# A change to a kernel

A Trainium2 kernel in raw Bass. Each change is traced through the code before it is run; then its result is given, and at the end why.

## The inputs

The reference program's inputs, by name, type and shape:

~~~text
x: float32 [32, 128, 512]
ctx_512: float32 [32, 128, 128]
g_xattn: float32 [1]
g_ffn: float32 [1]
L0_ffn_Wg1: float32 [8, 512]
L0_ffn_Wg2: float32 [8, 8]
L0_ffn_Wup: float32 [8, 256, 512]
L0_ffn_bup: float32 [8, 256]
L0_ffn_Wdown: float32 [8, 512, 256]
L0_ffn_bdown: float32 [8, 512]
~~~

## The kernel

This version passes the check below. Parts that the changes do not touch are left out, as marked.

~~~python
import concourse.bass as bass
from concourse import mybir
from contextlib import ExitStack
F32 = mybir.dt.float32
F32R = mybir.dt.float32r
BF16 = mybir.dt.bfloat16
I32 = mybir.dt.int32
U32 = mybir.dt.uint32
ALU = mybir.AluOpType
ACT = mybir.ActivationFunctionType
X_AXIS = mybir.AxisListType.X
P = 128
B, S, D = 32, 128, 512
KV, G, HD = 8, 4, 16
H = KV * G
E, HE = 8, 256
DC, HC = D // P, HE // P
# ... lines 18 to 42 stand in the diff
def wait(eng, sem, value):
    if not isinstance(value, int) or value > 0:
        eng.wait_ge(sem, value)
def pipeline(eng, step, steps, first, last, unroll):
    for s in range(first):
        step(s, s % unroll)
    with eng.Fori(0, (last - first) // unroll) as i:
        for u in range(unroll):
            step(i * unroll + (first + u), (first + u) % unroll)
# ... lines 52 to 68 stand in the diff
        def sb(name, shape, dt, stack=top):
            return stack.enter_context(nc.sbuf_tensor(name, shape, dt))
        def sem(name):
# ... lines 72 to 83 stand in the diff
        p12 = ExitStack()
# ... lines 85 to 105 stand in the diff
        c_in = [sb(f"c_in{i}", [P, P], F32, p1) for i in range(2)]
        q_perm = sb("q_perm", [P, D], F32, p1)
        q_t = [sb(f"q_t{i}", [P, D], F32, p1) for i in range(RING)]
# ... lines 109 to 111 left out
        slot_i = [sb(f"slot_i{i}", [P, 2], I32, p1) for i in range(RING)]
# ... lines 113 to 115 left out
        z_t = sb("z_t", [P, D], F32, p1)
# ... lines 117 to 123 left out
        before = sb("before", [P, P], BF16, p1)
# ... lines 125 to 146 left out
        pos = sb("pos", [P, E], F32, p1)
# ... lines 148 to 154 left out
        y1 = [sb(f"y1_{i}", [P, D], F32, p23) for i in range(YRING)]
        y2 = [sb(f"y2_{i}", [P, D], F32, p23) for i in range(YRING)]
        coef = [sb(f"coef{i}", [P, B], F32, p23) for i in range(2)]
        rows_all = sb("rows_all", [P, 2 * B], I32, p23)
# ... lines 159 to 165 left out
        y_sb = [sb(f"y_sb{i}", [P, D], F32, p2) for i in range(2)]
        egap = sb("egap", [P, B], F32, p2)
        p2.close()
# ... lines 169 to 177 stand in the diff
        bank_q, bank_a, bank_b, bank_c = (top.enter_context(nc.psum_tensor(f"bank_{n}", [P, 512], F32)) for n in "qabc")
        bank = [s_ps[:, 0:512], s_ps[:, 512:1024], st_ps[:, 0:512], st_ps[:, 512:1024],
                bank_q[:, :], bank_a[:, :], bank_b[:, :], bank_c[:, :]]
        const_ready = sem("const_ready")
# ... lines 182 to 203 left out
        rank_done, pos_done, run_done, slot_done, sloti_done, slotall_done = (
            sem(n) for n in ("rank_done", "pos_done", "run_done", "slot_done", "sloti_done", "slotall_done"))
# ... lines 206 to 213 stand in the diff
            sem(n) for n in ("ft_done", "zh_done", "zl_done", "up_done", "u_done", "tanh_done", "h_done"))
        ht_done, hh_done, hl_done, dn_done, y_done = (sem(n) for n in ("ht_done", "hh_done", "hl_done", "dn_done", "y_done"))
        y_stored = [sem(f"y_stored{i}") for i in range(2)]
        held = [sem(f"held{i}") for i in range(1)]
        y1_loaded = [sem(f"y1_loaded{i}") for i in range(YRING)]
        y2_loaded = [sem(f"y2_loaded{i}") for i in range(YRING)]
# ... lines 220 to 228 stand in the diff
        block = top.enter_context(nc.Block())
        def ring2(b, p, per=16):
            return (b - p) * (per // 2) + per
# ... lines 232 to 234 left out
        def _(sp):
            def step(s, u):
# ... lines 237 to 244 left out
                if valid(b):
                    wait(sp, z_done, b - 1)
                    wait(sp, res_stored[p], ring2(b - 2, p))
                    sp.dma_start(x_res[p][:, :], x_d[bass.ds(b, 1), :, :].rearrange("a s d -> (a s) d")).then_inc(res_loaded[p], 16)
                b = s - O_LOAD
# ... lines 250 to 272 stand in the diff
            sp.wait_ge(v_done, B)
            sp.wait_ge(qt_done, B)
            sp.wait_ge(st_done[1], 2 * B)
            sp.wait_ge(pv_done, 2 * B)
            sp.dma_start(bup[:, :], bup_d.to_broadcast([P, E * HE])).then_inc(bup_loaded, 16)
            sp.dma_start(bdn[:, :], bdn_d.to_broadcast([P, E * D])).then_inc(bdn_loaded, 16)
            for p in range(2):
# ... lines 280 to 285 stand in the diff
                             ).then_inc(r_loaded[m % RRING], 16)
# ... lines 287 to 303 stand in the diff
                sp.dma_start(out_d[m:m + 1, :, :].rearrange("a s d -> (a s) d"), r_in[m % RRING][:, :]
# ... lines 305 to 324 stand in the diff
            def hold(i, n):
                wait(pool, held[i], n)
                g.tensor_tensor(tock[:, i:i + 1], tick[:, :], tick[:, :], ALU.mult).then_inc(held[i], 1)
            g.memset(ident_f[:, :], 0.0).then_inc(const_ready, 1)
            g.memset(ident_b[:, :], 0.0).then_inc(const_ready, 1)
            g.memset(before[:, :], 0.0).then_inc(const_ready, 1)
            g.memset(ones_b[:, :], 1.0).then_inc(const_ready, 1)
# ... lines 332 to 352 stand in the diff
            g.affine_select(out=before[:, :], in_=before[:, :], compare_op=ALU.is_ge, fill=1.0, base=0,
                            pattern=[[-1, P]], channel_multiplier=1).then_inc(const_ready, 1)
# ... lines 355 to 359 left out
            last = g.memset(v_aug[0][:, :].rearrange("p (k c) -> p k c", c=32)[:, :, HD:HD + 1], 1.0)
            for i in range(1, RING):
                last = g.memset(v_aug[i][:, :].rearrange("p (k c) -> p k c", c=32)[:, :, HD:HD + 1], 1.0)
            last.then_inc(const_ready, 1)
            def step(s, u):
# ... lines 365 to 381 left out
                if valid(b7):
                    pool.wait_ge(sloti_done, b7 + 1)
# ... lines 384 to 390 stand in the diff
                    wait(pool, n_done, b0)
# ... lines 392 to 431 stand in the diff
            a = nc.scalar
            act.dma_start(gates_raw[:, 0:1], gx_d.rearrange("(a n) -> a n", a=1).to_broadcast([P, 1])).then_inc(const_dma, 16)
            act.dma_start(gates_raw[:, 1:2], gf_d.rearrange("(a n) -> a n", a=1).to_broadcast([P, 1])).then_inc(const_dma, 16)
# ... lines 435 to 441 stand in the diff
                b1, p1_, r1 = s - O_NORM, (u - O_NORM) % 2, (u - O_NORM) % RING
                b3, p3_ = s - O_ST, (u - O_ST) % 2
                b4 = s - O_OUT
                b5 = s - O_GATE
# ... lines 446 to 487 left out
                    o_out(b4, 1)
# ... lines 489 to 508 stand in the diff
                t, p = s - 3, (u - 3) % 2
                if valid(t, TILES):
# ... lines 511 to 514 left out
                if valid(t, TILES):
                    act.wait_ge(ft_done, t + 1)
# ... lines 517 to 528 stand in the diff
                    act.wait_ge(u_done, t + 1)
# ... lines 530 to 537 left out
            tile_pipeline(act, tile_step)
# ... lines 539 to 545 stand in the diff
            v.tensor_scalar(parity[:, 0:1], parity[:, 1:2], -1.0, 1.0, ALU.mult, ALU.add).then_inc(parity_done, 1)
# ... lines 547 to 564 left out
            def step_of(ins):
                link[0] += 1
                ins.then_inc(tab_step, 1)
# ... lines 568 to 629 stand in the diff
                if n == 0:
                    dve.wait_ge(exp2_done, 1)
                    then(v.tensor_scalar(coef[0][:, :], egap[:, :], 1.0, None, ALU.add))
                if n == 1:
                    then(v.reciprocal(coef[0][:, :], coef[0][:, :]))
                if n == 2:
                    dve.wait_ge(gate_ready, 1)
                    then(v.tensor_scalar(coef[0][:, :], coef[0][:, :], gates[:, 1:2], None, ALU.mult))
                if n == 3:
                    v.tensor_tensor(coef[1][:, :], coef[0][:, :], egap[:, :], ALU.mult).then_inc(coef_step, 1)
            def step(s, u):
# ... lines 641 to 683 left out
                if valid(b5):
                    dve.wait_ge(o_stats, b5 + 1)
# ... lines 686 to 694 stand in the diff
                    dve.wait_ge(lg2_done, b6 + 1)
# ... lines 696 to 739 left out
                if valid(b6):
                    dve.wait_ge(idxf_done, b6 + 1)
                    v.tensor_scalar(m1[p6_][:, :], e_diff[:, 0:E], idxf[:, 0:1], None,
# ... lines 743 to 760 stand in the diff
                t, p = s - 3, (u - 3) % 2
                if valid(t, TILES):
# ... lines 763 to 789 left out
                if valid(t, TILES):
                    dve.wait_ge(tanh_done, t + 1)
# ... lines 792 to 811 stand in the diff
                                       ALU.mult, ALU.add).then_inc(late1, 1)
                dve.wait_ge(late1, i + 1)
                dve.wait_ge(y2_late_in[i], 16)
                v.scalar_tensor_tensor(r_late[i][:, :], y2_late[i][:, :], coef[1][:, m:m + 1], r_late[i][:, :],
                                       ALU.mult, ALU.add).then_inc(late2, 1)
# ... lines 817 to 823 stand in the diff
                b1, p1_ = s - O_NORM, (u - O_NORM) % 2
                b2, r2 = s - O_S, (u - O_S) % RING
                b3, p3_, r3 = s - O_ST, (u - O_ST) % 2, (u - O_ST) % RING
                b4, p4_, r4 = s - O_OUT, (u - O_OUT) % 2, (u - O_OUT) % RING
                b5, q5 = s - O_GATE, (u - O_GATE) % RING
                b6 = s - O_ROUTE
                b7, p7_ = s - O_SLOT, (u - O_SLOT) % 2
                ends = isinstance(s, int)
# ... lines 832 to 921 left out
                if valid(b1):
# ... lines 923 to 933 left out
                    for g_ in range(G):
                        last = t_.transpose(bank_q[:, P * g_:P * g_ + P], q_perm[:, P * g_:P * g_ + P], ident_f[:, :])
                    last.then_inc(qt_done, 1)
                scores(3)
                if valid(b5):
# ... lines 939 to 943 left out
                    for c in range(DC):
                        last = t_.transpose(bank_c[:, P * c:P * c + P], z[q5][:, P * c:P * c + P], ident_f[:, :])
                    last.then_inc(zt_done, 1)
# ... lines 947 to 960 stand in the diff
                t, p, r = s - 1, (u - 1) % 2, (u - 1) % RING
                if valid(t, TILES):
                    pe.wait_ge(tile_loaded[r], ring4(t, r, 16))
                    for c in range(DC):
                        last = t_.transpose(bank[p][:, P * c:P * c + P], z_s[r][:, P * c:P * c + P], ident_f[:, :])
                    last.then_inc(ft_done, 1)
                t, p = s - 3, (u - 3) % 2
                if valid(t, TILES):
                    pe.wait_ge(h_done, t + 1)
                    for c in range(HC):
                        last = t_.transpose(bank[4 + p][:, P * c:P * c + P], t_sb[p][:, P * c:P * c + P], ident_f[:, :])
# ... lines 972 to 1023 left out
~~~

## The check

Each version is built for the chip and then run in the instruction-level simulator with its race detector on. The run must end, and the outputs must be finite and agree with the reference within bounds. A version can fail by a data race, a semaphore race, a deadlock, NaN or inf, wrong values, a read of memory that it has not written, or a refusal by the build. The simulator fills memory that was never written with NaN and refuses most reads of bytes that still belong to an earlier tile.

## Change 1, to the kernel above

~~~diff
--- before.py
+++ after.py
@@ -18,25 +18,35 @@
 PAIRS = KV // 2
 ROWS32 = 2 * HD
 HALF = G * P
-NA = 21
-NB = B - NA
-SPLIT = ((0, NA), (NA, NB))
-REGION = tuple(P + n * S for _, n in SPLIT)
-NTILES = tuple(2 * n + E - 1 for _, n in SPLIT)
-TILE0 = (0, NTILES[0])
-TILES = sum(NTILES)
-ROWS = tuple(E * n for n in REGION)
+SEG = (11, 18, 25, 32)
+GAP = SEG[1] - SEG[0]
+STAGES = len(SEG) + 1
+KNOWN = STAGES - 1
+GROUPS = STAGES * E
+NM = SEG[-2]
+NL = B - NM
+REGION = B * S + P
+ROWS = E * REGION
+TILES = 2 * B + E - 1
+EARLY = 2 * SEG[0] - (E - 1)
+FROM = (0, EARLY, 2 * SEG[0], 2 * SEG[1], 2 * SEG[2])
+CHUNK = 7
+CHUNKS = -(-B // CHUNK)
+CAPMAX = SEG[2]
 WCHUNK = 512
 WCOLS = E * (DC * HE + HC * D)
 DOWN0 = E * DC * HE
 EPS = 1e-5
-TAB0 = 30
+TAB0 = 32
+LOOP1 = 28
 O_LOAD, O_NORM, O_S, O_ST, O_OUT, O_GATE, O_ROUTE, O_SLOT = range(8)
 STEPS = B + O_SLOT
 LOOP0 = 12
 YRING = 3
 RRING = 4
-MIX0 = NTILES[0] + 9
+MIX = ([37 + 13 * i // 10 for i in range(SEG[0])] + [52 + 2 * i for i in range(GAP)]
+       + [66 + 3 * i // 2 for i in range(GAP)])
+TSTEPS = TILES + 6
 RING = 4
 def valid(b, n=B):
     return not isinstance(b, int) or 0 <= b < n
@@ -52,17 +62,15 @@
     for s in range(last, steps):
         step(s, s % unroll)
 def tile_pipeline(eng, step):
-    for s in range(TILES + 4):
+    for s in range(TSTEPS):
         step(s, s % 16, s == 0)
-def split_at(b):
-    return isinstance(b, int) and b >= NA
-def part_of(t):
-    return 1 if isinstance(t, int) and t >= NTILES[0] else 0
 def mixed_at(s):
-    return [m for m in range(NA) if isinstance(s, int) and MIX0 + m * (TILES + 2 - MIX0) // (NA - 1) == s]
+    return [m for m in range(NM) if MIX[m] == s]
+def tiles_through(n):
+    return 2 * n + E - 1
 def block_kernel(nc, x_d, ctx_d, gx_d, gf_d, wg1_d, wg2_d, w_d, bup_d, bdn_d, out_d):
-    slots_d = [nc.dram_tensor(f"slots{i}", (ROWS[i], D), F32, kind="Internal").ap() for i in range(2)]
-    y_d = [nc.dram_tensor(f"expert_out{i}", (NTILES[i] * P, D), F32, kind="Internal").ap() for i in range(2)]
+    slots_d = nc.dram_tensor("slots", (ROWS, D), F32, kind="Internal").ap()
+    y_d = nc.dram_tensor("expert_out", (TILES * P, D), F32, kind="Internal").ap()
     x2_d = nc.dram_tensor("x2_scratch", (B, S, D), F32, kind="Internal").ap()
     top = ExitStack()
     with top:
@@ -72,12 +80,12 @@
             return top.enter_context(nc.semaphore(name))
         slot_all = sb("slot_all", [P, 2 * B], F32)
         gap_all = sb("gap_all", [P, B], F32)
-        run = [sb(f"run{i}", [P, E], F32) for i in range(2)]
-        ebase = [sb(f"ebase{i}", [P, E], F32) for i in range(2)]
+        filled = sb("filled", [P, (B + 1) * E], F32)
+        ends = sb("ends", [P, E], I32)
         tick = sb("tick", [P, 1], F32)
         tock = sb("tock", [P, 3], F32)
         ident_f = sb("ident_f", [P, P], F32)
-        iota_t = sb("iota_t", [P, NTILES[0]], F32)
+        iota_t = sb("iota_t", [P, TILES], F32)
         e_diff = sb("e_diff", [P, E * E], F32)
         gates = sb("gates", [P, 2], F32)
         gates_raw = sb("gates_raw", [P, 2], F32)
@@ -85,21 +93,19 @@
         w_hi = sb("w_hi", [P, WCOLS], F32R, p12)
         w_lo = sb("w_lo", [P, WCOLS], F32R, p12)
         z_s = [sb(f"z_s{i}", [P, D], F32, p12) for i in range(RING)]
-        count = sb("count", [P, E], F32, p12)
-        ntile = sb("ntile", [P, E], F32, p12)
-        tend = sb("tend", [P, E], F32, p12)
-        row0 = sb("row0", [P, E], F32, p12)
-        past = sb("past", [P, NTILES[0] * E], F32, p12)
-        pastw = sb("pastw", [P, NTILES[0] * E], F32, p12)
-        tile_e = sb("tile_e", [P, NTILES[0]], F32, p12)
-        tile_r = sb("tile_r", [P, NTILES[0]], F32, p12)
+        count = sb("count", [P, GROUPS], F32, p12)
+        cap = sb("cap", [P, GROUPS], F32, p12)
+        tend = sb("tend", [P, GROUPS], F32, p12)
+        row0 = sb("row0", [P, GROUPS], F32, p12)
+        drop = sb("drop", [P, GROUPS], F32, p12)
+        first_e = sb("first_e", [P, GROUPS], F32, p12)
+        past = sb("past", [P, 2 * CHUNK * GROUPS], F32, p12)
+        part_r = sb("part_r", [P, TILES], F32, p12)
+        tile_r = sb("tile_r", [P, TILES], F32, p12)
         tab_e = sb("tab_e", [P, TILES], I32, p12)
         tab_r = sb("tab_r", [P, TILES], I32, p12)
         upto = sb("upto", [P, E * E], F32, p12)
-        upton = sb("upton", [P, E * E], F32, p12)
-        live = sb("live", [P, NTILES[0]], F32, p12)
-        drop = sb("drop", [P, E + 1], F32, p12)
-        shift = sb("shift", [P, 2 * NA], F32, p12)
+        shift = sb("shift", [P, 2 * CHUNK], F32, p12)
         p1 = ExitStack()
         wst = sb("wst", [P, WCHUNK], F32, p1)
         x_in = [sb(f"x_in{i}", [P, D], F32, p1) for i in range(2)]
@@ -169,9 +175,9 @@
         p23.close()
         p12.close()
         p3 = ExitStack()
-        r_late = [sb(f"r_late{i}", [P, D], F32, p3) for i in range(NB)]
-        y1_late = [sb(f"y1_late{i}", [P, D], F32, p3) for i in range(NB)]
-        y2_late = [sb(f"y2_late{i}", [P, D], F32, p3) for i in range(NB)]
+        r_late = [sb(f"r_late{i}", [P, D], F32, p3) for i in range(NL)]
+        y1_late = [sb(f"y1_late{i}", [P, D], F32, p3) for i in range(NL)]
+        y2_late = [sb(f"y2_late{i}", [P, D], F32, p3) for i in range(NL)]
         p3.close()
         s_ps = top.enter_context(nc.psum_tensor("s_ps", [P, 2 * HALF], F32))
         st_ps = top.enter_context(nc.psum_tensor("st_ps", [P, 2 * HALF], F32))
@@ -206,8 +212,8 @@
         scattered = [sem(f"scattered{i}") for i in range(RING)]
         phase1_over = sem("phase1_over")
         bup_loaded, bdn_loaded, scatter_over = sem("bup_loaded"), sem("bdn_loaded"), sem("scatter_over")
-        tab_step, pads_done, exp2_done, coef_step, rows_done = (
-            sem(n) for n in ("tab_step", "pads_done", "exp2_done", "coef_step", "rows_done"))
+        tab_step, zero_done, ends_done, pads_done, exp2_done, coef_step, rows_done = (
+            sem(n) for n in ("tab_step", "zero_done", "ends_done", "pads_done", "exp2_done", "coef_step", "rows_done"))
         tab_done = [sem(f"tab_done{i}") for i in range(2)]
         tile_loaded = [sem(f"tile_loaded{i}") for i in range(RING)]
         ft_done, zh_done, zl_done, up_done, u_done, tanh_done, h_done = (
@@ -220,9 +226,9 @@
         r_loaded = [sem(f"r_loaded{i}") for i in range(RRING)]
         mix1, scaled, mix2 = sem("mix1"), sem("scaled"), sem("mix2")
         stored = [sem(f"stored{i}") for i in range(RRING)]
-        y1_late_in = [sem(f"y1_late_in{i}") for i in range(NB)]
-        y2_late_in = [sem(f"y2_late_in{i}") for i in range(NB)]
-        r_late_in = [sem(f"r_late_in{i}") for i in range(NB)]
+        y1_late_in = [sem(f"y1_late_in{i}") for i in range(NL)]
+        y2_late_in = [sem(f"y2_late_in{i}") for i in range(NL)]
+        r_late_in = [sem(f"r_late_in{i}") for i in range(NL)]
         late1, late2, late_out = sem("late1"), sem("late2"), sem("late_out")
         def expert_of(eng, t):
             return eng.value_load(tab_e[0:1, bass.ds(t, 1)], min_val=0, max_val=E - 1)
@@ -250,23 +256,17 @@
                 if valid(b):
                     wait(sp, w_lo_done, b)
                     sp.dma_start(wst[:, :], w_d[bass.ds(b, 1), :, :].rearrange("a p n -> (a p) n")).then_inc(w_loaded, 16)
-                if isinstance(s, int) and s == 2:
-                    sp.wait_ge(const_ready, 24)
-                    for i in range(2):
-                        sp.dma_start(slots_d[i].rearrange("(e r) d -> r e d", e=E)[0:P, :, :],
-                                     z_t[:, :].unsqueeze(1).to_broadcast([P, E, D])).then_inc(pads_done, 16)
                 b, p = s - O_GATE, (u - O_GATE) % 2
                 if valid(b):
                     sp.wait_ge(res_done, b + 1)
                     sp.dma_start(x2_d[bass.ds(b, 1), :, :].rearrange("a s d -> (a s) d"), x_res[p][:, :]).then_inc(res_stored[p], 16)
-            pipeline(sp, step, STEPS, LOOP0, NA + O_SLOT, RING)
-            sp.wait_ge(pads_done, 32)
-            for b in range(NA - RING, NA):
+            pipeline(sp, step, STEPS, LOOP0, LOOP1, RING)
+            for b in range(SEG[0] - RING, SEG[0]):
                 sp.wait_ge(scattered[b % RING], ring4(b, b % RING, 32))
             sp.wait_ge(tab_done[0], 1)
             for t in range(RING):
-                row = sp.value_load(tab_r[0:1, t:t + 1], min_val=0, max_val=ROWS[0] - P)
-                sp.dma_start(z_s[t][:, :], slots_d[0][bass.ds(row, P), :]).then_inc(tile_loaded[t], 16)
+                row = sp.value_load(tab_r[0:1, t:t + 1], min_val=0, max_val=ROWS - P)
+                sp.dma_start(z_s[t][:, :], slots_d[bass.ds(row, P), :]).then_inc(tile_loaded[t], 16)
             sp.wait_ge(w_lo_done, B)
             sp.wait_ge(n_done, B)
             sp.wait_ge(kt_done, B)
@@ -280,6 +280,11 @@
                 sp.wait_ge(res_stored[p], ring2(B - 2 + p, p))
             sp.drain().then_inc(phase1_over, 1)
             sp.wait_ge(phase1_over, 4)
+            sp.wait_ge(ends_done, 1)
+            sp.wait_ge(zero_done, 1)
+            for e in range(E):
+                row = sp.value_load(ends[0:1, e:e + 1], min_val=0, max_val=ROWS - P)
+                sp.dma_start(slots_d[bass.ds(row, P), :], y1[0][:, :]).then_inc(pads_done, 16)
             def load_residual(m):
                 wait(sp, stored[m % RRING], 16 * (m // RRING))
                 sp.dma_start(r_in[m % RRING][:, :], x2_d[m:m + 1, :, :].rearrange("a s d -> (a s) d")
@@ -287,17 +292,16 @@
             def tile_step(s, u, fresh):
                 t, p = s - 4, u % 2
                 if valid(t, TILES):
-                    part = part_of(t)
                     sp.wait_ge(y_done, t + 1)
-                    sp.dma_start(y_d[part][bass.ds((t - TILE0[part]) * P, P), :], y_sb[p][:, :]).then_inc(y_stored[p], 16)
-                if isinstance(s, int) and s >= 40 and s < 40 + RRING:
-                    if s == 40:
+                    sp.dma_start(y_d[t * P:(t + 1) * P, :], y_sb[p][:, :]).then_inc(y_stored[p], 16)
+                if MIX[0] - 8 <= s < MIX[0] - 8 + RRING:
+                    if s == MIX[0] - 8:
                         sp.wait_ge(scatter_over, 1)
-                    load_residual(s - 40)
+                    load_residual(s - (MIX[0] - 8))
                 for m in mixed_at(s - 3):
                     store_mixed(m)
                 for m in mixed_at(s - 4):
-                    if m + RRING < NA:
+                    if m + RRING < NM:
                         load_residual(m + RRING)
             def store_mixed(m):
                 sp.wait_ge(mix2, m + 1)
@@ -305,20 +309,20 @@
                              ).then_inc(stored[m % RRING], 16)
             tile_pipeline(sp, tile_step)
             sp.wait_ge(dn_done, TILES)
-            for i in range(NB):
-                sp.dma_start(r_late[i][:, :], x2_d[NA + i:NA + i + 1, :, :].rearrange("a s d -> (a s) d")
+            for i in range(NL):
+                sp.dma_start(r_late[i][:, :], x2_d[NM + i:NM + i + 1, :, :].rearrange("a s d -> (a s) d")
                              ).then_inc(r_late_in[i], 16)
-            for s in (TILES + 4, TILES + 5):
+            for s in range(TSTEPS, TSTEPS + 4):
                 for m in mixed_at(s - 3):
                     store_mixed(m)
-            for i in range(NB):
+            for i in range(NL):
                 sp.wait_ge(late2, i + 1)
-                sp.dma_start(out_d[NA + i:NA + i + 1, :, :].rearrange("a s d -> (a s) d"), r_late[i][:, :]
+                sp.dma_start(out_d[NM + i:NM + i + 1, :, :].rearrange("a s d -> (a s) d"), r_late[i][:, :]
                              ).then_inc(late_out, 16)
             for q in range(RRING):
-                last = NA - 1 - (NA - 1 - q) % RRING
+                last = NM - 1 - (NM - 1 - q) % RRING
                 sp.wait_ge(stored[q], 16 * (last // RRING + 1))
-            sp.wait_ge(late_out, 16 * NB)
+            sp.wait_ge(late_out, 16 * NL)
         @block.gpsimd
         def _(pool):
             g = nc.gpsimd
@@ -332,21 +336,17 @@
             g.memset(minus_half[:, :], -0.5).then_inc(const_ready, 1)
             g.memset(eps[:, :], EPS).then_inc(const_ready, 1)
             g.memset(tick[:, :], 1.0).then_inc(const_ready, 1)
-            g.memset(z_t[:, :], 0.0).then_inc(const_ready, 1)
             for i in range(RING):
                 g.memset(v_aug[i][:, :], 0.0).then_inc(const_ready, 1)
             g.memset(nm_parts[:, :], 0.0).then_inc(const_ready, 1)
             g.memset(tooth[:, :], 1.0).then_inc(const_ready, 1)
-            for i in range(2):
-                g.iota(ebase[i][:, :], [[REGION[i], E]], base=P, channel_multiplier=0,
-                       allow_small_or_imprecise_dtypes=True).then_inc(const_ready, 1)
-                g.iota(run[i][:, :], [[REGION[i], E]], base=P, channel_multiplier=0,
-                       allow_small_or_imprecise_dtypes=True).then_inc(const_ready, 1)
-            g.iota(iota_t[:, :], [[1, NTILES[0]]], base=0, channel_multiplier=0,
+            g.iota(filled[:, 0:E], [[REGION, E]], base=0, channel_multiplier=0,
+                   allow_small_or_imprecise_dtypes=True).then_inc(const_ready, 1)
+            g.iota(iota_t[:, :], [[1, TILES]], base=0, channel_multiplier=0,
                    allow_small_or_imprecise_dtypes=True).then_inc(const_ready, 1)
             g.iota(e_diff[:, :], [[-1, E], [1, E]], base=0, channel_multiplier=0,
                    allow_small_or_imprecise_dtypes=True).then_inc(const_ready, 1)
-            pool.wait_ge(const_ready, 20)
+            pool.wait_ge(const_ready, 16)
             for m in (ident_f, ident_b):
                 g.affine_select(out=m[:, :], in_=m[:, :], compare_op=ALU.not_equal, fill=1.0, base=0,
                                 pattern=[[-1, P]], channel_multiplier=1).then_inc(const_ready, 1)
@@ -384,7 +384,7 @@
                     hold(0, b7)
                     for j in range(2):
                         g.indirect_dma_start(
-                            out=slots_d[int(split_at(b7))], out_offset=bass.IndirectOffsetOnAxis(ap=slot_i[q7][:, j:j + 1], axis=0),
+                            out=slots_d, out_offset=bass.IndirectOffsetOnAxis(ap=slot_i[q7][:, j:j + 1], axis=0),
                             in_=z[q7][:, :], in_offset=None).then_inc(scattered[q7], 16)
                 if valid(b0):
                     pool.wait_ge(n_mv, b0 + 1)
@@ -392,40 +392,45 @@
                     g.tensor_tensor(ve_n[:, :], mv_n[:, 1:2], eps[:, :], ALU.add).then_inc(n_ve, 1)
                     pool.wait_ge(n_ve, b0 + 1)
                     g.tensor_tensor(rs_n[:, :], ve_n[:, :], minus_half[:, :], ALU.pow).then_inc(n_rs, 1)
-            pipeline(pool, step, STEPS, LOOP0, NA + O_SLOT, RING)
+            pipeline(pool, step, STEPS, LOOP0, LOOP1, RING)
             for q in range(RING):
                 pool.wait_ge(scattered[q], ring4(B - RING + q, q, 32))
             pool.drain().then_inc(scatter_over, 1)
-            pool.wait_ge(rows_done, 1)
-            for p in range(2):
-                last = NTILES[0] - 1 - (NTILES[0] - 1 - p) % 2
-                pool.wait_ge(y_stored[p], ring2(last, p))
-            def gather(m):
+            pool.wait_ge(phase1_over, 4)
+            g.memset(y1[0][:, :], 0.0).then_inc(zero_done, 1)
+            pool.wait_ge(pads_done, 16 * E)
+            def stored_through(n):
+                for p in range(2):
+                    pool.wait_ge(y_stored[p], ring2(n - 1 - (n - 1 - p) % 2, p))
+            def gather(m, n):
                 for j, (y, done, read) in enumerate(((y2, y2_loaded, mix1), (y1, y1_loaded, mix2))):
                     wait(pool, read, m - YRING + 1)
-                    g.indirect_dma_start(out=y[m % YRING][:, :], out_offset=None, in_=y_d[0],
+                    g.indirect_dma_start(out=y[m % YRING][:, :], out_offset=None,
+                                         in_=y_d[0:tiles_through(n) * P, :],
                                          in_offset=bass.IndirectOffsetOnAxis(
                                              ap=rows_all[:, 2 * m + 1 - j:2 * m + 2 - j], axis=0)
                                          ).then_inc(done[m % YRING], 16)
-            for m in range(NA + YRING - 1):
-                if m < NA:
-                    gather(m)
+            for m in range(NM + YRING - 1):
+                if m < NM:
+                    pool.wait_ge(rows_done, m // CHUNK + 1)
+                    n = next(x for x in SEG if m < x)
+                    if m == 0 or m in SEG:
+                        stored_through(tiles_through(n))
+                    gather(m, n)
                 n = m - YRING + 1
                 if n >= 0:
                     pool.wait_ge(r_loaded[n % RRING], 16 * (n // RRING + 1))
                     pool.wait_ge(mix1, n + 1)
                     g.tensor_tensor(r_in[n % RRING][:, :], r_in[n % RRING][:, :], y1[n % YRING][:, :],
                                     ALU.add).then_inc(mix2, 1)
-            pool.wait_ge(rows_done, 2)
+            pool.wait_ge(rows_done, CHUNKS)
             pool.wait_ge(dn_done, TILES)
-            for p in range(2):
-                last = TILES - 1 - (TILES - 1 - p) % 2
-                pool.wait_ge(y_stored[p], ring2(last, p))
-            for i in range(NB):
+            stored_through(TILES)
+            for i in range(NL):
                 for j, (y, done) in enumerate(((y1_late, y1_late_in), (y2_late, y2_late_in))):
-                    g.indirect_dma_start(out=y[i][:, :], out_offset=None, in_=y_d[1],
+                    g.indirect_dma_start(out=y[i][:, :], out_offset=None, in_=y_d,
                                          in_offset=bass.IndirectOffsetOnAxis(
-                                             ap=rows_all[:, 2 * (NA + i) + j:2 * (NA + i) + j + 1], axis=0)
+                                             ap=rows_all[:, 2 * (NM + i) + j:2 * (NM + i) + j + 1], axis=0)
                                          ).then_inc(done[i], 16)
         @block.scalar
         def _(act):
@@ -435,7 +440,7 @@
             act.dma_start(wg1[:, :], wg1_d).then_inc(const_dma, 16)
             act.dma_start(wg2[:, :], wg2_d).then_inc(const_dma, 16)
             act.wait_ge(const_dma, 64)
-            act.wait_ge(const_ready, 24)
+            act.wait_ge(const_ready, 20)
             a.activation(gates[:, :], gates_raw[:, :], ACT.Tanh).then_inc(gate_ready, 1)
             act.wait_ge(gate_ready, 1)
             def step(s, u):
@@ -489,20 +494,18 @@
                 if valid(b3):
                     exps(b3, 0, 1)
                 if valid(b5):
-                    if isinstance(b5, int) and b5 == 0:
-                        act.wait_ge(pads_done, 32)
                     act.wait_ge(zt_done, b5 + 1)
                     wait(act, lg1_done, b5)
                     a.activation(z_t[:, :], bank_c[:, :], ACT.Copy).then_inc(zt_copied, 1)
                 if valid(s):
                     act.wait_ge(w_loaded, 16 * (s + 1))
                     a.activation(w_hi[:, bass.ds(s * WCHUNK, WCHUNK)], wst[:, :], ACT.Copy).then_inc(w_hi_done, 1)
-            pipeline(act, step, STEPS, LOOP0, NA + O_SLOT, RING)
+            pipeline(act, step, STEPS, LOOP0, LOOP1, RING)
             act.wait_ge(gap_done, B)
             act.drain().then_inc(phase1_over, 1)
             act.wait_ge(phase1_over, 4)
             act.wait_ge(tab_done[0], 2)
-            for b in range(NA - RING, NA):
+            for b in range(SEG[0] - RING, SEG[0]):
                 act.wait_ge(scattered[b % RING], ring4(b, b % RING, 32))
             a.activation(egap[:, :], gap_all[:, :], ACT.Exp).then_inc(exp2_done, 1)
             def tile_step(s, u, fresh):
@@ -517,12 +520,13 @@
                     wait(act, up_done, t - 1)
                     a.activation(zh[p][:, :], bank[p][:, :], ACT.Copy).then_inc(zh_done, 1)
                     if t + RING < TILES:
-                        n, part = t + RING, part_of(t + RING)
-                        if n == NTILES[0]:
+                        n = t + RING
+                        if n == EARLY:
                             act.wait_ge(tab_done[1], 1)
                             act.wait_ge(scatter_over, 1)
-                        row = act.value_load(tab_r[0:1, n:n + 1], min_val=0, max_val=ROWS[part] - P)
-                        act.dma_start(z_s[n % RING][:, :], slots_d[part][bass.ds(row, P), :]
+                            act.wait_ge(pads_done, 16 * E)
+                        row = act.value_load(tab_r[0:1, n:n + 1], min_val=0, max_val=ROWS - P)
+                        act.dma_start(z_s[n % RING][:, :], slots_d[bass.ds(row, P), :]
                                       ).then_inc(tile_loaded[n % RING], 16)
                 t, p = s - 2, (u - 2) % 2
                 if valid(t, TILES):
@@ -539,7 +543,7 @@
         @block.vector
         def _(dve):
             v = nc.vector
-            dve.wait_ge(const_ready, 24)
+            dve.wait_ge(const_ready, 20)
             dve.wait_ge(parity_done, 2)
             v.tensor_reduce(parity[:, 1:2], tooth[:, :], X_AXIS, ALU.add).then_inc(parity_done, 1)
             dve.wait_ge(parity_done, 3)
@@ -568,62 +572,139 @@
             def then(ins):
                 step_of(ins)
                 dve.wait_ge(tab_step, link[0])
-            def tables(part, n):
-                first, nb = SPLIT[part]
-                nt, t0 = NTILES[part], TILE0[part]
-                cols = slice(2 * first, 2 * (first + nb))
-                ov = past[:, 0:E * nb].rearrange("p (e i) -> p e i", e=E)
-                un = upton[:, :].rearrange("p (e i) -> p e i", e=E)
-                pv_ = past[:, 0:nt * E].rearrange("p (t e) -> p t e", e=E)
-                pw_ = pastw[:, 0:nt * E].rearrange("p (t e) -> p t e", e=E)
-                bv = pastw[:, 0:2 * nb * E].rearrange("p (n e) -> p n e", e=E)
+            def groups(t, lo, hi):
+                return t[:, lo * E:hi * E].rearrange("p (j e) -> p j e", e=E)
+            def spread(n):
+                return filled[:, 0:E].unsqueeze(1).to_broadcast([P, n, E])
+            def tiles_of(lo, hi):
+                cells = past[:, 0:(hi - lo) * E * CAPMAX].rearrange("p (g i) -> p g i", i=CAPMAX)
+                then(v.scalar_tensor_tensor(
+                    cells, count[:, lo * E:hi * E].unsqueeze(2).to_broadcast([P, (hi - lo) * E, CAPMAX]), 1.0 / P,
+                    iota_t[:, 0:CAPMAX].unsqueeze(1).to_broadcast([P, (hi - lo) * E, CAPMAX]), ALU.mult, ALU.is_gt))
+                then(v.tensor_reduce(cap[:, lo * E:hi * E], cells, X_AXIS, ALU.add))
+            def ends_of(lo, hi):
+                cells = past[:, 0:(hi - lo) * E * E].rearrange("p (j e i) -> p j e i", e=E, i=E)
+                then(v.tensor_tensor(
+                    cells, upto[:, :].rearrange("p (e i) -> p e i", e=E).unsqueeze(1).to_broadcast([P, hi - lo, E, E]),
+                    groups(count, lo, hi).unsqueeze(2).to_broadcast([P, hi - lo, E, E]), ALU.mult))
+                return cells
+            def counted(n):
                 if n == 0:
-                    dve.wait_ge(run_done, first + nb)
-                    step_of(v.tensor_tensor(count[:, :], run[part][:, :], ebase[part][:, :], ALU.subtract))
-                    then(v.tensor_scalar(upto[:, :], e_diff[:, :], 0.0, None, ALU.is_le))
+                    dve.wait_ge(run_done, SEG[2])
+                    step_of(v.tensor_scalar(upto[:, :], e_diff[:, :], 0.0, None, ALU.is_le))
+                    step_of(v.scalar_tensor_tensor(count[:, 0:E], filled[:, SEG[0] * E:(SEG[0] + 1) * E], float(1 - P),
+                                                   filled[:, 0:E], ALU.add, ALU.subtract))
+                    then(v.tensor_tensor(
+                        groups(count, 1, KNOWN),
+                        filled[:, SEG[0] * E:(SEG[0] + 3 * GAP) * E].rearrange("p (j n) -> p j n", j=3)[:, :, 0:E],
+                        spread(3), ALU.subtract))
                 if n == 1:
-                    then(v.scalar_tensor_tensor(ov, count[:, :].unsqueeze(2).to_broadcast([P, E, nb]), 1.0 / P,
-                                                iota_t[:, 0:nb].unsqueeze(1).to_broadcast([P, E, nb]),
+                    tiles_of(0, 2)
+                if n == 2:
+                    tiles_of(2, KNOWN)
+                if n == 3:
+                    step_of(v.tensor_copy(count[:, 0:E], cap[:, 0:E]))
+                    then(v.tensor_tensor(count[:, E:KNOWN * E], cap[:, E:KNOWN * E], cap[:, 0:(KNOWN - 1) * E],
+                                         ALU.subtract))
+                if n == 4:
+                    ends_of(0, KNOWN)
+                if n == 5:
+                    then(v.tensor_reduce(groups(tend, 0, KNOWN), past[:, 0:KNOWN * E * E].rearrange(
+                        "p (j e i) -> p j e i", e=E, i=E), X_AXIS, ALU.add))
+                if 6 <= n < 6 + KNOWN - 1:
+                    carried(n - 5)
+                if n == 9:
+                    then(v.tensor_tensor(row0[:, 0:KNOWN * E], cap[:, 0:KNOWN * E], tend[:, 0:KNOWN * E], ALU.subtract))
+                    then(v.scalar_tensor_tensor(groups(row0, 0, KNOWN), groups(row0, 0, KNOWN), float(P), spread(KNOWN),
+                                                ALU.mult, ALU.add))
+                if n == 10:
+                    then(v.tensor_tensor(drop[:, 0:KNOWN * E - 1], row0[:, 1:KNOWN * E], row0[:, 0:KNOWN * E - 1],
+                                         ALU.subtract))
+            def carried(j):
+                then(v.tensor_scalar(tend[:, j * E:(j + 1) * E], tend[:, j * E:(j + 1) * E], tend[:, j * E - 1:j * E],
+                                     None, ALU.add))
+            def stage_rows(j, n):
+                lo, hi = max(j * E - 1, 0), j * E + E - 1
+                nt = TILES - FROM[j]
+                cells = past[:, 0:nt * (hi - lo)].rearrange("p (t g) -> p t g", t=nt)
+                if n == 0:
+                    then(v.tensor_tensor(cells, iota_t[:, FROM[j]:TILES].unsqueeze(2).to_broadcast([P, nt, hi - lo]),
+                                         tend[:, lo:hi].unsqueeze(1).to_broadcast([P, nt, hi - lo]), ALU.is_ge))
+                if n == 1:
+                    then(v.tensor_tensor(cells, cells, drop[:, lo:hi].unsqueeze(1).to_broadcast([P, nt, hi - lo]),
+                                         ALU.mult))
+                if n == 2:
+                    then(v.tensor_reduce(part_r[:, FROM[j]:TILES], cells, X_AXIS, ALU.add))
+                    if j == 0:
+                        then(v.scalar_tensor_tensor(tile_r[:, :], iota_t[:, :], float(P), part_r[:, :], ALU.mult,
+                                                    ALU.add))
+                    else:
+                        then(v.tensor_tensor(tile_r[:, FROM[j]:TILES], tile_r[:, FROM[j]:TILES],
+                                             part_r[:, FROM[j]:TILES], ALU.add))
+            def entries(i, n):
+                lo, hi = ((0, EARLY), (EARLY, TILES))[i]
+                cells = past[:, 0:(hi - lo) * (E - 1)].rearrange("p (t e) -> p t e", e=E - 1)
+                spare = past[:, (hi - lo) * (E - 1):(hi - lo) * E]
+                if n == 0:
+                    if i == 0:
+                        then(v.tensor_scalar(part_r[:, lo:hi], tile_r[:, lo:hi], row0[:, 0:1], None, ALU.add))
+                    else:
+                        then(v.tensor_scalar(spare, iota_t[:, lo:hi], tend[:, GROUPS - 1:GROUPS], None,
+                                             ALU.is_lt))
+                        then(v.scalar_tensor_tensor(part_r[:, lo:hi], tile_r[:, lo:hi], row0[:, 0:1], spare,
+                                                    ALU.add, ALU.mult))
+                if n == 1:
+                    v.tensor_copy(tab_r[:, lo:hi], part_r[:, lo:hi]).then_inc(tab_done[i], 1)
+                    then(v.tensor_tensor(cells, part_r[:, lo:hi].unsqueeze(2).to_broadcast([P, hi - lo, E - 1]),
+                                         filled[:, 1:E].unsqueeze(1).to_broadcast([P, hi - lo, E - 1]), ALU.is_ge))
+                if n == 2:
+                    then(v.tensor_reduce(spare, cells, X_AXIS, ALU.add))
+                    v.tensor_copy(tab_e[:, lo:hi], spare).then_inc(tab_done[i], 1)
+            def last_counted(n):
+                at = slice(KNOWN * E, GROUPS)
+                if n == 0:
+                    then(v.tensor_tensor(count[:, at], filled[:, B * E:(B + 1) * E], filled[:, 0:E], ALU.subtract))
+                if n == 1:
+                    cells = past[:, 0:E * B].rearrange("p (g i) -> p g i", i=B)
+                    then(v.scalar_tensor_tensor(cells, count[:, at].unsqueeze(2).to_broadcast([P, E, B]), 1.0 / P,
+                                                iota_t[:, 0:B].unsqueeze(1).to_broadcast([P, E, B]),
                                                 ALU.mult, ALU.is_gt))
+                    then(v.tensor_reduce(cap[:, at], cells, X_AXIS, ALU.add))
                 if n == 2:
-                    then(v.tensor_reduce(ntile[:, :], ov, X_AXIS, ALU.add))
+                    then(v.tensor_tensor(count[:, at], cap[:, at], cap[:, (KNOWN - 1) * E:KNOWN * E], ALU.subtract))
+                    cells = ends_of(KNOWN, STAGES)
+                    then(v.tensor_reduce(groups(tend, KNOWN, STAGES), cells, X_AXIS, ALU.add))
                 if n == 3:
-                    step_of(v.memset(drop[:, E:E + 1], 0.0))
-                    then(v.tensor_tensor(un, upto[:, :].rearrange("p (e i) -> p e i", e=E),
-                                         ntile[:, :].unsqueeze(1).to_broadcast([P, E, E]), ALU.mult))
+                    carried(KNOWN)
+                    then(v.tensor_tensor(row0[:, at], cap[:, at], tend[:, at], ALU.subtract))
                 if n == 4:
-                    then(v.tensor_reduce(tend[:, :], un, X_AXIS, ALU.add))
-                    then(v.scalar_tensor_tensor(row0[:, :], tend[:, :], float(-P), run[part][:, :], ALU.mult, ALU.add))
-                if n == 5:
-                    step_of(v.tensor_copy(drop[:, 0:1], row0[:, 0:1]))
-                    then(v.tensor_tensor(drop[:, 1:E], row0[:, 1:E], row0[:, 0:E - 1], ALU.subtract))
-                if n == 6:
-                    then(v.tensor_tensor(pv_, iota_t[:, 0:nt].unsqueeze(2).to_broadcast([P, nt, E]),
-                                         tend[:, :].unsqueeze(1).to_broadcast([P, nt, E]), ALU.is_ge))
-                if n == 7:
-                    then(v.tensor_tensor(pw_, pv_, drop[:, 1:E + 1].unsqueeze(1).to_broadcast([P, nt, E]), ALU.mult))
-                if n == 8:
-                    then(v.tensor_reduce(tile_e[:, 0:nt], pv_, X_AXIS, ALU.add))
-                if n == 9:
-                    step_of(v.tensor_scalar(live[:, 0:nt], tile_e[:, 0:nt], float(E), None, ALU.is_lt))
-                    then(v.tensor_reduce(tile_r[:, 0:nt], pw_, X_AXIS, ALU.add))
-                if n == 10:
-                    then(v.scalar_tensor_tensor(tile_r[:, 0:nt], iota_t[:, 0:nt], float(P), tile_r[:, 0:nt],
-                                                ALU.mult, ALU.add))
-                if n == 11:
-                    v.scalar_tensor_tensor(tab_r[:, t0:t0 + nt], tile_r[:, 0:nt], row0[:, 0:1], live[:, 0:nt], ALU.add,
-                                           ALU.mult).then_inc(tab_done[part], 1)
-                    v.tensor_scalar(tab_e[:, t0:t0 + nt], tile_e[:, 0:nt], float(E - 1), None,
-                                    ALU.min).then_inc(tab_done[part], 1)
-                if n == 12:
-                    dve.wait_ge(slotall_done, first + nb)
-                    then(v.tensor_tensor(bv, slot_all[:, cols].unsqueeze(2).to_broadcast([P, 2 * nb, E]),
-                                         ebase[part][:, :].unsqueeze(1).to_broadcast([P, 2 * nb, E]), ALU.is_ge))
-                if n == 13:
-                    then(v.tensor_tensor(bv, bv, drop[:, 0:E].unsqueeze(1).to_broadcast([P, 2 * nb, E]), ALU.mult))
-                if n == 14:
-                    then(v.tensor_reduce(shift[:, 0:2 * nb], bv, X_AXIS, ALU.add))
-                if n == 15:
+                    then(v.scalar_tensor_tensor(row0[:, at], row0[:, at], float(P), filled[:, 0:E], ALU.mult, ALU.add))
+                    then(v.tensor_tensor(drop[:, KNOWN * E - 1:GROUPS - 1], row0[:, KNOWN * E:GROUPS],
+                                         row0[:, KNOWN * E - 1:GROUPS - 1], ALU.subtract))
+            def by_expert(n):
+                if n == 0:
+                    step_of(v.tensor_copy(first_e[:, :].rearrange("p (e j) -> p e j", e=E)[:, :, 0], filled[:, 0:E]))
+                    step_of(v.scalar_tensor_tensor(
+                        first_e[:, :].rearrange("p (e j) -> p j e", e=E)[:, 1:STAGES, :], groups(cap, 0, KNOWN), float(P),
+                        spread(KNOWN), ALU.mult, ALU.add))
+                    then(v.tensor_copy(past[:, 0:GROUPS].rearrange("p (e j) -> p j e", e=E), groups(row0, 0, STAGES)))
+                if n == 1:
+                    step_of(v.tensor_copy(drop[:, 0:1], past[:, 0:1]))
+                    then(v.tensor_tensor(drop[:, 1:GROUPS], past[:, 1:GROUPS], past[:, 0:GROUPS - 1], ALU.subtract))
+            def rows_of(i, n):
+                nb = min(CHUNK, B - i * CHUNK)
+                cols = slice(2 * CHUNK * i, 2 * (CHUNK * i + nb))
+                cells = past[:, 0:2 * nb * GROUPS].rearrange("p (n g) -> p n g", g=GROUPS)
+                if n == 0:
+                    if i == 0:
+                        dve.wait_ge(slotall_done, B)
+                    then(v.tensor_tensor(cells, slot_all[:, cols].unsqueeze(2).to_broadcast([P, 2 * nb, GROUPS]),
+                                         first_e[:, :].unsqueeze(1).to_broadcast([P, 2 * nb, GROUPS]), ALU.is_ge))
+                if n == 1:
+                    then(v.tensor_tensor(cells, cells, drop[:, :].unsqueeze(1).to_broadcast([P, 2 * nb, GROUPS]),
+                                         ALU.mult))
+                if n == 2:
+                    then(v.tensor_reduce(shift[:, 0:2 * nb], cells, X_AXIS, ALU.add))
                     v.tensor_tensor(rows_all[:, cols], slot_all[:, cols], shift[:, 0:2 * nb],
                                     ALU.subtract).then_inc(rows_done, 1)
             def weights_of_choices(n):
@@ -686,9 +767,9 @@
                 if valid(b7):
                     dve.wait_ge(rank_done, b7 + 1)
                     wait(dve, run_done, b7)
-                    so_far = run[int(split_at(b7))][:, :]
-                    v.tensor_tensor(pos[:, :], bank_b[:, 0:E], so_far, ALU.add).then_inc(pos_done, 1)
-                    v.tensor_tensor(so_far, so_far, bank_b[:, E:2 * E], ALU.add).then_inc(run_done, 1)
+                    v.tensor_tensor(pos[:, :], bank_b[:, 0:E], filled[:, bass.ds(b7 * E, E)], ALU.add).then_inc(pos_done, 1)
+                    v.tensor_tensor(filled[:, bass.ds(b7 * E + E, E)], filled[:, bass.ds(b7 * E, E)],
+                                    bank_b[:, E:2 * E], ALU.add).then_inc(run_done, 1)
                 if valid(b5):
                     v.bn_aggr(mv_o[:, :], st_o[:, :]).then_inc(o_mv, 1)
                 if valid(b6):
@@ -743,18 +824,28 @@
                                     ALU.is_equal).then_inc(masks_done, 1)
                     v.tensor_scalar(m2[p6_][:, :], e_diff[:, 0:E], idxf[:, 1:2], None,
                                     ALU.is_equal).then_inc(masks_done, 1)
-                if isinstance(s, int) and s >= TAB0:
-                    for n in range(3 * (s - TAB0), min(3 * (s - TAB0) + 3, 15)):
-                        tables(0, n)
-            pipeline(dve, step, STEPS, LOOP0, NA + O_SLOT, RING)
+                if isinstance(s, int) and TAB0 <= s < TAB0 + 4:
+                    for n in range(3 * (s - TAB0), min(3 * (s - TAB0) + 3, 11)):
+                        counted(n)
+                if isinstance(s, int) and s == TAB0 + 4:
+                    for n in range(3):
+                        stage_rows(0, n)
+                    for n in range(3):
+                        entries(0, n)
+                if isinstance(s, int) and s == TAB0 + 5:
+                    for j in range(1, KNOWN):
+                        for n in range(3):
+                            stage_rows(j, n)
+            pipeline(dve, step, STEPS, LOOP0, LOOP1, RING)
             dve.wait_ge(run_done, B)
+            v.tensor_copy(ends[:, :], filled[:, B * E:(B + 1) * E]).then_inc(ends_done, 1)
             dve.wait_ge(w_lo_done, B)
             dve.drain().then_inc(phase1_over, 1)
             dve.wait_ge(phase1_over, 4)
             dve.wait_ge(tab_done[0], 2)
             expert = {}
             def tile_step(s, u, fresh):
-                if s - 2 == NTILES[0]:
+                if s - 2 == EARLY:
                     dve.wait_ge(tab_done[1], 2)
                 if valid(s - 2, TILES):
                     expert[s - 2] = expert_of(dve, s - 2)
@@ -792,20 +883,26 @@
                     wait(dve, ht_done, t - 1)
                     v.scalar_tensor_tensor(t_sb[p][:, :], t_sb[p][:, :], 1.0, u_sb[p][:, :], ALU.add,
                                            ALU.mult).then_inc(h_done, 1)
-                if s == 6:
-                    tables(0, 15)
-                if 8 <= s < 12:
-                    weights_of_choices(s - 8)
-                if 14 <= s < 30:
-                    tables(1, s - 14)
+                if 0 <= s < 5:
+                    last_counted(s)
+                if 5 <= s < 8:
+                    stage_rows(KNOWN, s - 5)
+                if 8 <= s < 11:
+                    entries(1, s - 8)
+                if 11 <= s < 13:
+                    by_expert(s - 11)
+                if 13 <= s < 13 + 3 * CHUNKS:
+                    rows_of((s - 13) // 3, (s - 13) % 3)
+                if 28 <= s < 32:
+                    weights_of_choices(s - 28)
                 for m in mixed_at(s - 1):
                     dve.wait_ge(scaled, m + 1)
                     dve.wait_ge(y1_loaded[m % YRING], 16 * (m // YRING + 1))
                     v.scalar_tensor_tensor(y1[m % YRING][:, :], y1[m % YRING][:, :], coef[0][:, m:m + 1],
                                            y2[m % YRING][:, :], ALU.mult, ALU.add).then_inc(mix1, 1)
             tile_pipeline(dve, tile_step)
-            for i in range(NB):
-                m = NA + i
+            for i in range(NL):
+                m = NM + i
                 dve.wait_ge(r_late_in[i], 16)
                 dve.wait_ge(y1_late_in[i], 16)
                 v.scalar_tensor_tensor(r_late[i][:, :], y1_late[i][:, :], coef[0][:, m:m + 1], r_late[i][:, :],
@@ -817,7 +914,7 @@
         @block.tensor
         def _(pe):
             t_ = nc.tensor
-            pe.wait_ge(const_ready, 24)
+            pe.wait_ge(const_ready, 20)
             pe.wait_ge(const_dma, 64)
             pe.wait_ge(pick_done, 2)
             def step(s, u):
@@ -947,14 +1044,14 @@
                 if valid(b4):
                     pe.wait_ge(att_done, 2 * b4 + 1)
                     rows_back(b4, 1)
-            pipeline(pe, step, STEPS, LOOP0, NA + O_SLOT, RING)
+            pipeline(pe, step, STEPS, LOOP0, LOOP1, RING)
             pe.drain().then_inc(phase1_over, 1)
             pe.wait_ge(phase1_over, 4)
             pe.wait_ge(tab_done[0], 2)
             expert = [None, None]
             def tile_step(s, u, fresh):
                 expert[1] = expert[0]
-                if isinstance(s, int) and s - 2 == NTILES[0]:
+                if isinstance(s, int) and s - 2 == EARLY:
                     pe.wait_ge(tab_done[1], 2)
                 if valid(s - 2, TILES):
                     expert[0] = expert_of(pe, s - 2)
~~~

### Trace

1. Hunks in order.
   - Constants: SEG=(11,18,25,32), GAP=7, STAGES=5, KNOWN=4, GROUPS=40, NM=25, NL=7, REGION=4224, ROWS=33792, TILES=71, EARLY=15, FROM=(0,15,22,36,50), CHUNKS=5.
   - One `slots_d` and one `y_d` replace the pairs.
   - `filled` keeps every prefix; `ends`, `cap`, `first_e` and `part_r` are new; `run`, `ebase` and `pastw` go.
   - SP: the early zero pads go, and pads at the expert ends come after phase 1.
   - Pool: const counts, zeroing of `y1[0]`, staged gathers.
   - ACT and PE: waits at EARLY.
   - DVE: table code rewritten.

2. const_ready. Removed are the `z_t` memset (1) and four iotas; one iota is added, so the net is minus four. 20→16 inside Pool and 24→20 outside match. `z_t` is now first written by the ACT copy from `bank_c`, over its whole width; its pad reader is gone with the pad.

3. Loop bounds. LOOP1=28 equals the old NA+7. The loop covers s=12..27 in four trips. At b7=0 the read is `filled[0:8]`, written by iota. b7 writes columns 8(b7+1).., and `wait(dve, run_done, b7)` precedes the next read. The last write is 256:264 of 264.

4. Are the tile counts right? Stage 0 uses (filled[11]-127-base)/128 > i, which is the floor; 22 tiles' worth of rows over 8 experts gives at least 15 full tiles, which is EARLY. Stages 1..4 use ceilings at 11, 18, 25 and 32. The strided slice `filled[88:256]` as 3×56 picks columns 88, 144 and 200, that is 11, 18 and 25. CAPMAX=25 holds ceil(25·128/128). `run_done >= 25` is met by b7=24 at s=31, before s=32.

5. Does `past` (560 columns) hold each use? tiles_of: 16·25=400. stage_rows(0): 71·7=497. stage_rows(1): 56·8=448. entries(1): 56·8=448. rows_of: 14·40=560. last_counted: 8·32=256. All fit. In entries, `spare` lies after `cells`, so writing the cells keeps it.

6. Row arithmetic. row0 = 128(cap-tend)+base, and `drop` telescopes along groups, so tile t starts at 128t+row0[group]. Stage j touches only t≥FROM[j]; its first threshold tend[8j-1] is at least 15, 22, 36, 50, so nothing is missed. The last drop read is index 38; index 39 is first written in by_expert. rows_of subtracts row0 of the last group whose first_e is at or below the slot; an empty group of stages 0 to 3 shares its start with the next and is passed over. Values stay far below 2^24, the limit the Trainium skill's VectorE page gives for exact integers.

7. Same-engine DVE order. Each dependent read follows `then`, which waits `tab_step`. The unsynchronised tails (copies to tab_r and tab_e, the subtraction into rows_all) only leave a later overwrite of their inputs. The page says the next op does not start until the pipe empties; its warning concerns read-after-write, and the tails are read only by others, behind tab_done and rows_done; before each of those later overwrites DVE also waits for an increment of its own that was issued after the tail. The 4-D operands of ends_of have three free dimensions, which the three 3-D patterns of tensor_tensor hold.

8. Is unwritten DRAM read? Early tiles 0..14 are full with rows of batches 0..10, and both loaders wait `scattered` through batch 10. Later tiles, from n==15, wait `tab_done[1]`, `scatter_over` and `pads_done >= 128`. Pads cover end..end+127, and a partial tile runs at most 127 rows past its end. Dead tiles take row 0 and expert 0, also covered. The greatest end is 7·4224+4096=33664=ROWS-P, within value_load's bound.

9. Pads. Pool waits phase1_over 4 after its scatters complete, zeroes `y1[0]` and raises zero_done; SP waits that, which also orders pads after every scatter. ends_done precedes the loads of `ends`. Pool waits pads_done 128 before any gather refills `y1[0]`. No cycle: Pool needs the four other engines' phase-1 ends, none of which needs zero_done. The name `ends` in the PE step is local to that function.

10. Do early loads race with running scatters in the single `slots_d`? Scatters of later batches write rows at or above filled[11], and pads write at the ends; full early tiles stop below filled[11]. The bytes are disjoint in fact. A detector working by the whole declared tensor could object; one working by the rows moved does not. The printed pair of unordered scatters j=0,1 names the same whole tensor and passed, though both are on one queue. This remains the least certain point.

11. Gather order. tiles_through gives 29, 43, 57. The source slice ends exactly at tiles already stored, and later SP stores go beyond it. m=0 needs tile 28, stored by SP at s=32; MIX[0]=37. m=11 needs tile 42 at s=46 against MIX 52; m=18 needs tile 56 at s=60 against 66. Could Pool's block at m=18 starve SP? By s=60 SP wants mix2 for MIX≤57, m≤13, done by Pool's trip m=15. No cycle.

12. Table timing. entries(1) ends at DVE s=10; the first use of tile 15 is at s=17. rows_of ends at 27, weights at 31, mixing starts at 38. Pool's rows_done waits are m//7+1≤4, then 5.

13. Ends of loops. MIX's last is 75; DVE runs s up to 76. SP stores m=24 at s=78, in the trailing range 77..80. Residual reload of m=24 comes from m=20 (MIX 69) at s=73. Late rows 25..31 wait dn_done 71 and stored_through(71); 21 buffers of 2 KiB lie where 33 did.

14. Space: the top tiles grow by 1048 bytes and p12 shrinks by about 544; net growth is about half a KiB.

15. Weighing: arithmetic, counts and waits close. The riskiest access is the early `slots_d[bass.ds(row, P), :]` load beside later scatters, closed by the floor count in stage 0 and the wait on scattered through batch 10. The forecast is a pass, with a race report as the main alternative.

Verdict before the run: it passes the check (chance of passing: 72 in 100).

### Result

The version passed the check. It also gave the right result on a Trainium2 chip.

## Why change 1 passed

A near version deadlocked:

~~~text
DeadlockException: Deadlock detected!
simulate(): machine quiescent with 7 timeline(s) still parked — deadlock:
  The program has branches, so an instruction said to be still to come may never run.
  Core 0: PL is stuck at I-1717 (TensorTensor, kernel.py:423): mix1 (Sem211) is 24 and must be >= 25. Everything found on this core that adds to it has run; DVE I-8404 (TensorScalarPtr, kernel.py:900) is the last in program order.
  Core 0: ACT is stuck at I-16691 (EventSemaphore, just after kernel.py:539): barrier_Pool_Activation_PE_DVE_SP_release (Sem97) is 0 and must be >= 1. PL I-16700 (EventSemaphore) would add 4, but comes 34 instructions after I-1717, where PL is stuck.
[cut]
~~~

From that version to this one:

~~~diff
--- before.py
+++ after.py
@@ -47,5 +47,5 @@
 MIX = ([37 + 13 * i // 10 for i in range(SEG[0])] + [52 + 2 * i for i in range(GAP)]
        + [66 + 3 * i // 2 for i in range(GAP)])
-TSTEPS = TILES + 5
+TSTEPS = TILES + 6
 RING = 4
 def valid(b, n=B):
@@ -403,8 +403,9 @@
                 for p in range(2):
                     pool.wait_ge(y_stored[p], ring2(n - 1 - (n - 1 - p) % 2, p))
-            def gather(m):
+            def gather(m, n):
                 for j, (y, done, read) in enumerate(((y2, y2_loaded, mix1), (y1, y1_loaded, mix2))):
                     wait(pool, read, m - YRING + 1)
-                    g.indirect_dma_start(out=y[m % YRING][:, :], out_offset=None, in_=y_d,
+                    g.indirect_dma_start(out=y[m % YRING][:, :], out_offset=None,
+                                         in_=y_d[0:tiles_through(n) * P, :],
                                          in_offset=bass.IndirectOffsetOnAxis(
                                              ap=rows_all[:, 2 * m + 1 - j:2 * m + 2 - j], axis=0)
@@ -413,8 +414,8 @@
                 if m < NM:
                     pool.wait_ge(rows_done, m // CHUNK + 1)
-                    for first, n in zip((0,) + SEG, SEG):
-                        if m == first:
-                            stored_through(tiles_through(n))
-                    gather(m)
+                    n = next(x for x in SEG if m < x)
+                    if m == 0 or m in SEG:
+                        stored_through(tiles_through(n))
+                    gather(m, n)
                 n = m - YRING + 1
                 if n >= 0:
~~~

The place that the near version broke is the length of the tile loop. `MIX` ends with 66 + 3*6//2 = 75, for m = 24. DVE mixes in `for m in mixed_at(s - 1)`, so it issues that mix at s = 76. The loop is `for s in range(TSTEPS)`. With `TSTEPS = TILES + 6` = 77, s reaches 76, so the 25th `then_inc(mix1, 1)` is issued.

The near version had `TSTEPS = TILES + 5` = 76, so s stopped at 75 and m = 24 was never mixed. Its message says this: Pool is stuck in the `TensorTensor` (I-1717) because mix1 is 24 and must be >= 25, and DVE I-8404 is the last in program order that adds to it. Pool's `pool.wait_ge(mix1, n + 1)` at n = 24 needs 25. ACT is only stuck at the closing barrier, which Pool would add to after I-1717.

The deciding rule comes from the code and the message: a `wait_ge` ends only if the increments that its producers issue add up to at least the value it asks for. The other hunks narrow `in_` to `y_d[0:tiles_through(n) * P, :]` and rewrite the staged wait, which still falls at m = 0, 11 and 18. Neither can supply the missing increment. The near version with only the `TSTEPS` line changed was not run.

The trace in hindsight. The forecast was right. Step 13 decided it: last `MIX` 75, DVE up to s = 76, SP storing m = 24 at 78. It did not point to this as the narrow margin.

Step 12 is false in "the first use of tile 15 is at s=17". PE transposes tile 15 at s = 16, and ACT loads it earlier, at t = 11; s = 17 is the expert lookup.

Step 7 is false in "the next op does not start until the pipe empties" as a general rule: the Trainium skill's VectorE page adds that a next op that is not held starts earlier. Its "the tails are read only by others" is false too: DVE itself reads `tab_e`, in `expert_of(dve, s - 2)`. That read is safe because it lies behind DVE's own waits for `tab_done[0]` and `tab_done[1]` to reach 2.

The doubt in step 10, early loads beside later scatters in one `slots_d`, is settled for the simulator by its pass; the chip run gave the right result.

To carry over. When a change reschedules work inside a software pipeline by a table of step numbers, add each engine's offset to the table's last entry and check that this step still lies in that engine's loop or its trailing range.
